# A change to a kernel

A Trainium2 kernel in raw Bass. Each change is traced through the code before it is run; then its result is given, and at the end why.

## The inputs

From the reference program:

~~~python
kernel_name = 'mk_decoder_postln_d1_seqx_r8_d9b96c'
~~~

The reference program's inputs, by name, type and shape:

~~~text
x: float32 [1, 1024, 128]
ctx_1024: float32 [1, 6404, 128]
L0_attn_U: float32 [128, 32]
L0_xattn_Wq: float32 [128, 128]
L0_xattn_bq: float32 [128]
L0_xattn_Wk: float32 [128, 128]
L0_xattn_bk: float32 [128]
L0_xattn_Wv: float32 [128, 128]
L0_xattn_bv: float32 [128]
L0_xattn_Wo: float32 [128, 128]
L0_xattn_bo: float32 [128]
L0_ffn_clip_x: float32 [1]
L0_ffn_clip_down: float32 [1]
L0_ffn_w_gate: float32 [352, 128]
L0_ffn_w_up: float32 [352, 128]
L0_ffn_w_down: float32 [128, 352]
~~~

## The kernel

This version passes the check below. Parts that the changes do not touch are left out, as marked.

~~~python
import math
from contextlib import ExitStack
import concourse.bass as bass
from concourse import mybir
F32 = mybir.dt.float32
BF16 = mybir.dt.bfloat16
I32 = mybir.dt.int32
ALU = mybir.AluOpType
ACT = mybir.ActivationFunctionType
AX = mybir.AxisListType
P = 128
D = 128
R = 32
T = 1024
TQ = T // P
HQ = 512
S = 6404
NT = -(-S // P)
LAST = S - (NT - 1) * P
CT = 3
NC = NT // CT
CK = CT * P
H = 16
DH = D // H
G = 4
NG = H // G
R2 = 2
G2 = G // R2
KR = 59
W2 = P // R2
K_LOAD = 16 * 3 * R2
Q_LOAD = 16 * 4 * R2
BU = 3
KS = 4
BPC = CT * G // BU
NP = 8
VPC = 4
AHEAD = 5
V_AHEAD = 2 * VPC
DVE_ROWS = 5
PHASES = NG * (T // HQ)
LAST_UNITS = (CT - 1) * G + 1
LAST_BPC = LAST_UNITS // BU
BPP = (NC - 1) * BPC + LAST_BPC
BLOCKS = PHASES * BPP
I = 352
IT = -(-I // P)
ISPANS = [(P, 0, 2), (I - 2 * P, 2, 3)]
EPS = 1e-5
QMAX = 127.0
ROUND = 1.5 * 2.0 ** 23
SCORE_LIMIT = 60.0
ROUNDED = 1.0 + 2.0 ** -7
SCALE = float(DH) ** -0.5
LOG2E = math.log2(math.e)
QSCALE = SCALE * LOG2E
EW = 512
EH = EW // 2
E_BLOCK = BPC - 2
E_UNITS = NC - 2
# ... lines 61 to 63 left out
E_MIN = -116.0
E_STEPS = 10
E_TAKEN = 4
assert NT == NC * CT and 2 * BPC == NP and NC % KS == 1 and NG % KS == 0 and LAST <= P // G
assert LAST_UNITS % BU == 0 and LAST_BPC == 3 and BLOCKS % NP == 0
def decoder_layer(nc, x, ctx_in, U, Wq, bq, Wk, bk, Wv, bv, Wo, bo, clip_x, clip_down,
                  w_gate, w_up, w_down, out, score_limit=SCORE_LIMIT):
    stack = ExitStack()
    with stack:
        def sb(name, shape, dt=F32):
            return stack.enter_context(nc.sbuf_tensor(name, shape, dt))
        def sem(name):
            return stack.enter_context(nc.semaphore(name))
        k_parts_dram = nc.dram_tensor("k_parts_dram", [NC, 3, P, CK], BF16, kind="Internal")
        q_parts_dram = nc.dram_tensor("q_parts_dram", [2, 3, P, HQ], BF16, kind="Internal")
        shift_dram = nc.dram_tensor("shift_dram", [2, NG, 3, G, HQ], BF16, kind="Internal")
        ps = stack.enter_context(nc.psum_tensor("ps", [P, 8, 512], F32))
        ACC = [6, 7]
# ... lines 82 to 86 left out
        eps_col = sb("eps_col", [P, 1])
# ... lines 88 to 92 left out
        wk_turned = sb("wk_turned", [D, D])
        wv_sb = sb("wv_sb", [D, D])
# ... lines 95 to 100 left out
        clips = sb("clips", [P, 2])
        sig = sb("sig", [P, 2])
# ... lines 103 to 111 left out
        mean_var = sb("mean_var", [P, TQ, 2])
        rstd = sb("rstd", [P, TQ])
# ... lines 114 to 116 left out
        x1_bo = sb("x1_bo", [P, TQ, D])
        x2 = sb("x2", [P, TQ, D])
        ctx_nat = sb("ctx_nat", [P, 4, CT, D])
        ctx_t = sb("ctx_t", [P, 2, CK])
        bias_rows = sb("bias_rows", [2, D])
        bias_turned = sb("bias_turned", [2, D])
        k_parts = sb("k_parts", [P, 4, 3, CK], BF16)
        q_parts = sb("q_parts", [P, 2, 3, HQ], BF16)
# ... lines 125 to 132 left out
        q_op = sb("q_op", [P, 2, G2, HQ], BF16)
# ... lines 134 to 174 left out
        x_loaded, u_loaded, w_loaded, ffn_w_loaded = (
            sem("x_loaded"), sem("u_loaded"), sem("w_loaded"), sem("ffn_w_loaded"))
# ... lines 177 to 187 left out
        res_ready, var_ready, std_ready, shift_ready = (
            sem("res_ready"), sem("var_ready"), sem("std_ready"), sem("shift_ready"))
        x1_dve, x1_act, x1_turned = sem("x1_dve"), sem("x1_act"), sem("x1_turned")
        x1_t_dve, x1_t_act = sem("x1_t_dve"), sem("x1_t_act")
        q_made, q_hi_ready, q_r_ready, q_mid_ready = (
            sem("q_made"), sem("q_hi_ready"), sem("q_r_ready"), sem("q_mid_ready"))
        sig_ready, bo_turned, bv_ready, bo_ready = (
            sem("sig_ready"), sem("bo_turned"), sem("bv_ready"), sem("bo_ready"))
        kq_ready, bound_made = sem("kq_ready"), sem("bound_made")
        ctx_turned, ctx_t_ready = sem("ctx_turned"), sem("ctx_t_ready")
        k_projected, v_projected = sem("k_projected"), sem("v_projected")
        k_hi_ready, k_r_ready, k_mid_ready = sem("k_hi_ready"), sem("k_r_ready"), sem("k_mid_ready")
        k_parts_ready, k_abs_ready = sem("k_parts_ready"), sem("k_abs_ready")
        v_ready_dve, v_ready_act, v_ready = sem("v_ready_dve"), sem("v_ready_act"), sem("v_ready")
        k_parts_written = [sem(f"k_parts_written{i}") for i in range(4)]
        q_parts_ready = [sem("q_parts_ready0"), sem("q_parts_ready1")]
        q_parts_written = [sem("q_parts_written0"), sem("q_parts_written1")]
        zero_shift_written, shift_written = sem("zero_shift_written"), sem("shift_written")
        flag_ready = sem("flag_ready")
        k_loaded = [sem(f"k_loaded{i}") for i in range(KS)]
        q_loaded = [sem("q_loaded0"), sem("q_loaded1")]
        v_staged = sem("v_staged")
        scores_done, probs_ready, values_done = sem("scores_done"), sem("probs_ready"), sem("values_done")
        acc_step, e_step, e_probs = sem("acc_step"), sem("e_step"), sem("e_probs")
# ... lines 212 to 218 left out
        class Chain:
            def __init__(self, engine, semaphore):
                self.engine, self.semaphore, self.count = engine, semaphore, 0
            def step(self, instruction):
                self.count += 1
                instruction.then_inc(self.semaphore, 1)
                self.engine.wait_ge(self.semaphore, self.count)
        x_rows = x.rearrange("a (p j) d -> (a p) j d", j=TQ)
        out_rows = out.rearrange("a (p j) d -> (a p) j d", j=TQ)
        ctx_flat = ctx_in.rearrange("a s d -> (a s) d")
        ctx_rows = ctx_flat[0:(NT - 1) * P, :].rearrange("(p j) d -> p j d", j=NT - 1)
        def row_bc(ap):
            v = ap.rearrange("(a n) -> a n", a=1)
            return bass.AP(v.tensor, v.offset, [[0, P], [1, ap.shape[0]]])
        def e_count(ph, c):
            return ph * E_UNITS + max(c - 1, 0) + 1
        def e_low(ap):
            return ap.bitcast(mybir.dt.int16).rearrange("p (t w) -> p t w", w=2)[:, :, 0]
        def turn_bank(n):
            return 4 if n <= TQ or n % 2 == 0 else 0
        def k_bank(n):
            return 5 if n <= TQ or n % 2 == 0 else 1
        def v_bank(n):
            return 6 if n <= TQ or n % 2 == 0 else 7
        def before(n):
            return n - 1 if n <= TQ else n - 2
        def wait_values_copied(engine, n):
            if n % 2:
                engine.wait_ge(v_ready_dve, n // 2 + 1)
            else:
                engine.wait_ge(v_ready_act, n // 2 + 1)
        block = stack.enter_context(nc.Block())
        def load_k(sp, slot, chunk, group, signal, counter=None, count=None):
            src = k_parts_dram[chunk, 0, group, :]
            rows = P // (NG * R2)
            starts = [[sp.snap(src.offset + n * (P * CK) + r * (rows * CK)) for r in range(R2)]
                      for n in range(3)]
            if counter is not None:
                sp.wait_ge(counter, count)
            for r in range(R2):
                for part, (a, copies) in enumerate(((0, 3), (24, 3), (48, 1))):
                    sp.dma_start(k_op[W2 * r + a:W2 * r + a + DH * copies, slot, :, :
                                      ].rearrange("p i t -> p (i t)"),
                                 bass.AP(src.tensor, starts[part][r],
                                         [[G2 * CK, DH], [0, copies], [1, G2 * CK]])
                                 ).then_inc(signal, 16)
        Q_PARTS = ((0, 3), (24, 3), (48, 1), (56, 3))
        def load_q(sp, slot, half, group_rows, group, signal, counter=None, count=None, only=None):
            src = q_parts_dram[half, 0, group_rows, :]
            rows = P // (NG * R2)
            starts = [sp.snap(src.offset + r * (rows * HQ)) for r in range(R2)]
            if counter is not None:
                sp.wait_ge(counter, count)
            for r in range(R2):
                for n, (a, parts) in enumerate(Q_PARTS):
                    if only is not None and only != r * len(Q_PARTS) + n:
                        continue
                    if a < 56:
                        sp.dma_start(q_op[W2 * r + a:W2 * r + a + DH * parts, slot, :, :
                                          ].rearrange("p i t -> p (i t)"),
                                     bass.AP(src.tensor, starts[r],
                                             [[G2 * HQ, DH], [P * HQ, parts], [1, G2 * HQ]])
                                     ).then_inc(signal, 16)
                        continue
                    sp.dma_start(q_op[W2 * r + a:W2 * r + a + parts, slot, :, :].rearrange("p i t -> p (i t)"),
                                 shift_dram[half, group, :, G2 * r:G2 * r + G2, :].rearrange("j i t -> j (i t)")
                                 ).then_inc(signal, 16)
# ... lines 286 to 343 left out
        def _(sp):
# ... lines 345 to 359 left out
            def store_k(n):
                sp.wait_ge(k_parts_ready, n + 1)
                sp.dma_start(k_parts_dram[n].rearrange("a p t -> p a t"), k_parts[:, n % 4]
                             ).then_inc(k_parts_written[n % 4], 16)
            def store_q(half):
                sp.wait_ge(q_parts_ready[half], 1)
                sp.dma_start(q_parts_dram[half].rearrange("a p t -> p a t"), q_parts[:, half]
                             ).then_inc(q_parts_written[half], 16)
            for n in range(4):
                load_ctx(n)
            for w, n in ((w_gate, 0), (w_up, 1)):
                for rows, a, b in ISPANS:
                    sp.dma_start(w_gu[0:rows, n, a:b, :],
                                 w[a * P:a * P + rows * (b - a), :].rearrange("(k p) h -> p k h", p=rows)
                                 ).then_inc(ffn_w_loaded, 16)
            sp.dma_start(w_dn[:], w_down).then_inc(ffn_w_loaded, 16)
            for j, clip in enumerate((clip_x, clip_down)):
                sp.dma_start(clips[:, j:j + 1], row_bc(clip)).then_inc(ffn_w_loaded, 16)
            sp.dma_start(wo_sb[:], Wo).then_inc(wo_loaded, 16)
            sp.dma_start(bo_bc[:], row_bc(bo)).then_inc(wo_loaded, 16)
# ... lines 380 to 392 left out
                        sp.wait_ge(consts_ready, 1)
                    sp.wait_ge(k_parts_written[c], 16)
                    load_k(sp, c, c, slice(0, 32), k_loaded[c])
            for n in range(NC - 6, NC - 3):
                store_k(n)
            store_q(0)
            sp.wait_ge(zero_shift_written, 16)
            sp.wait_ge(q_parts_written[0], 16)
            load_q(sp, 0, 0, slice(0, 32), 0, q_loaded[0])
            for n in range(NC - 3, NC):
                store_k(n)
            store_q(1)
            sp.wait_ge(q_parts_written[1], 16)
            def all_written():
                for slot in range(4):
                    sp.wait_ge(k_parts_written[slot], 16 * len(range(slot, NC, 4)))
# ... lines 409 to 420 left out
                def load(slot, before, chunk, group):
                    load_k(sp, slot, chunk, slice(32 * group, 32 * group + 32), k_loaded[slot],
                           scores_done, before + AHEAD)
# ... lines 424 to 443 left out
        def _(pool):
# ... lines 445 to 470 left out
            pool.memset(v_all[:, :, :, DH:DH + 1], 1.0)
            def lower_parts(n):
                pool.wait_ge(k_r_ready, n + 1)
                pool.tensor_copy(k_parts[:, n % 4, 1, :], kr[:, n % 4, :]).then_inc(k_mid_ready, 1)
                pool.wait_ge(k_mid_ready, n + 1)
                pool.tensor_tensor(k_parts[:, n % 4, 2, :], kr[:, n % 4, :], k_parts[:, n % 4, 1, :],
                                   ALU.subtract).then_inc(k_parts_ready, 1)
# ... lines 478 to 480 left out
            pool.tensor_copy(ident_bf[:], ident[:])
            pool.memset(ones_row[:], 1.0)
            pool.memset(q_op[:], 0.0).then_inc(consts_ready, 1)
            for n in range(2, NC - 2):
                lower_parts(n)
            pool.wait_ge(q_r_ready, 2)
            pool.tensor_copy(q_parts[:, 1, 1, :], qr[:, 1, :]).then_inc(q_mid_ready, 1)
            pool.wait_ge(q_mid_ready, 2)
            pool.tensor_tensor(q_parts[:, 1, 2, :], qr[:, 1, :], q_parts[:, 1, 1, :], ALU.subtract
                               ).then_inc(q_parts_ready[1], 1)
            lower_parts(NC - 2)
            lower_parts(NC - 1)
# ... lines 493 to 495 left out
            pool.tensor_tensor(
                x1_bo[:], x1[:],
                bass.AP(bo_bc[:].tensor, bo_bc[:].offset, [list(bo_bc[:].ap[0]), [0, TQ], [1, D]]),
                ALU.add).then_inc(x1_bo_ready, 1)
            wait_values_copied(pool, NC - 1)
            wait_values_copied(pool, NC - 2)
# ... lines 502 to 506 left out
            def stage(slot, m, tile, head):
                pool.wait_ge(v_ready, 1)
                pool.wait_ge(values_done, m * VPC + VPC)
                pool.tensor_copy(
                    v_op[:, slot].rearrange("p j (h d) -> p j h d", h=G),
                    v_all[:, bass.ds(tile, CT), head:head + G, :]).then_inc(v_staged, 1)
            def powers(ph, c):
                pool.wait_ge(e_step, E_STEPS * (e_count(ph, c) - 1) + 2)
                pool.tensor_scalar(e_pow[:], e_low(e_t[:]), float(2 ** 23), float(EXP2_LEAD),
                                   ALU.mult, ALU.add).then_inc(e_pow_ready, 1)
            for ph in range(PHASES):
                for c in range(NC):
# ... lines 519 to 523 left out
        def _(act):
# ... lines 525 to 529 left out
            act.dma_start(bias_rows[1:2, :], bq.rearrange("(a n) -> a n", a=1)).then_inc(w_loaded, 16)
            act.dma_start(wv_sb[:], Wv).then_inc(w_loaded, 16)
            act.dma_start(wq_sb[:], Wq).then_inc(w_loaded, 16)
            act.preload_act_table(ACT.Exp)
            act.wait_ge(x_turned, 2)
            act.activation(x_t[:, HQ:T], ps[:, 1, :], ACT.Copy).then_inc(x_t_act, 1)
            act.wait_ge(y_made, 1)
            act.activation(y_rhs[R:2 * R, :], ps[R:2 * R, 2, :], ACT.Square)
            act.wait_ge(y_made, 2)
            act.activation(y_rhs[3 * R:P, :], ps[3 * R:P, 3, :], ACT.Square).then_inc(y_ready_act, 1)
            def turn_ctx(n):
                act.wait_ge(ctx_turned, n + 1)
                if n >= 2:
                    act.wait_ge(v_projected, n - 1)
                act.activation(ctx_t[:, n % 2, :], ps[:, turn_bank(n), 0:CK], ACT.Copy
                               ).then_inc(ctx_t_ready, 1)
            def first_part(n):
                act.wait_ge(k_projected, n + 1)
                if n == 0:
                    act.wait_ge(bias_ready, 1)
                if n >= 4:
                    act.wait_ge(k_parts_written[n % 4], 16 * (n // 4))
                    act.wait_ge(k_abs_ready, n - 3)
                act.activation(k_parts[:, n % 4, 0, :], ps[:, k_bank(n), 0:CK], ACT.Identity,
                               bias=bias_cols[:, 0:1]).then_inc(k_hi_ready, 1)
            def copy_values(n):
                act.wait_ge(v_projected, n + 1)
                act.activation(v_all[:, n * CT:n * CT + CT, :, 0:DH],
                               ps[:, v_bank(n), 0:CK].rearrange("p (j h d) -> p j h d", j=CT, d=DH),
                               ACT.Copy).then_inc(v_ready_act, 1)
            turn_ctx(0)
            act.wait_ge(neg_n_ready, 1)
# ... lines 562 to 567 left out
                if j % 2 == 0:
                    copy_values(j)
                turn_ctx(j + 1)
            act.wait_ge(ffn_w_loaded, FFN_LOADS)
            act.activation(sig[:], clips[:], ACT.Exp, scale=-1.0).then_inc(sig_ready, 1)
            act.wait_ge(attn_o_done, 1)
            act.activation(o_t[:, 0:HQ], ps[:, 2, :], ACT.Copy).then_inc(o_t_act, 1)
            first_part(8)
            copy_values(8)
            turn_ctx(9)
            act.preload_act_table(ACT.Sqrt)
            first_part(9)
            turn_ctx(10)
            first_part(10)
            copy_values(10)
            turn_ctx(11)
            first_part(11)
            turn_ctx(12)
            act.wait_ge(var_ready, 1)
            act.activation(rstd[:], mean_var[:, :, 1], ACT.Sqrt, bias=eps_col[:]).then_inc(std_ready, 1)
            first_part(12)
            act.wait_ge(shift_ready, 1)
            for j in range(TQ // 2, TQ):
                last = act.activation(x1[:, j, :], res[:, j, :], ACT.Identity,
                                      scale=rstd[:, j:j + 1], bias=shift[:, j:j + 1])
            last.then_inc(x1_act, 1)
            copy_values(12)
            turn_ctx(13)
            act.wait_ge(x1_turned, 1)
            act.activation(x_t[:, 0:HQ], ps[:, 2, :], ACT.Copy).then_inc(x1_t_act, 1)
            first_part(13)
            def first_query_part(half):
                act.wait_ge(q_made, half + 1)
                act.activation(q_parts[:, half, 0, :], ps[:, 2 + half, :], ACT.Identity,
                               bias=bias_cols[:, 1:2]).then_inc(q_hi_ready, 1)
            first_query_part(0)
            act.preload_act_table(ACT.Exp)
            turn_ctx(14)
            first_part(14)
            copy_values(14)
            first_query_part(1)
            turn_ctx(15)
            turn_ctx(16)
            first_part(15)
            first_part(16)
            copy_values(16)
            act.wait_ge(k_parts_ready, NC)
            def exponentials(b, count, columns=BU * 512):
                act.wait_ge(scores_done, count)
                bank = BU * (b % 2)
                act.activation(probs[:, b % NP].rearrange("p u t -> p (u t)")[:, 0:columns],
                               ps[:, bank:bank + BU, :].rearrange("p u t -> p (u t)")[:, 0:columns],
                               ACT.Exp, scale=1.0 / LOG2E).then_inc(probs_ready, 1)
            def shared(s):
                return BU * 512 - EW if s == E_BLOCK else BU * 512
# ... lines 623 to 637 left out
            def norm(signal, target):
                act.wait_ge(dve_tail, signal)
                for j in range(DVE_ROWS, TQ):
                    last = act.activation(target[:, j, :], res[:, j, :], ACT.Identity,
                                          scale=rstd[:, j:j + 1], bias=shift[:, j:j + 1])
                return last
            act.wait_ge(dve_tail, TAIL_VAR2)
            act.activation(rstd[:], mean_var[:, :, 1], ACT.Sqrt, bias=eps_col[:]).then_inc(act_tail, 1)
            norm(TAIL_NORM2, x2).then_inc(act_tail, 1)
            act.preload_act_table(ACT.Silu)
# ... lines 648 to 667 left out
        def spread(dve, js):
            for j in js:
                last = dve.bn_stats(stats[:, j, :], res[:, j, :])
            return last
        def moments(dve):
            for j in range(TQ):
                last = dve.bn_aggr(mean_var[:, j, :], stats[:, j, :])
            return last
        def normalise(dve, target, js):
            for j in js:
                last = dve.tensor_scalar(target[:, j, :], res[:, j, :], mean_var[:, j, 0:1],
                                         rstd[:, j:j + 1], ALU.subtract, ALU.mult)
            return last
        @block.vector
        def _(dve):
# ... lines 683 to 705 left out
            def second_part(n):
                dve.wait_ge(k_hi_ready, n + 1)
                if n >= 4:
                    dve.wait_ge(k_parts_ready, n - 3)
                dve.scalar_tensor_tensor(out=kr[:, n % 4, :], in0=ps[:, k_bank(n), 0:CK],
                                         scalar=bias_cols[:, 0:1], in1=k_parts[:, n % 4, 0, :],
                                         op0=ALU.add, op1=ALU.subtract).then_inc(k_r_ready, 1)
            def absolute(n):
                dve.wait_ge(k_hi_ready, n + 1)
                dve.tensor_reduce(k_abs[:, n:n + 1], k_parts[:, n % 4, 0, :], AX.X, ALU.max,
                                  apply_absolute_value=True).then_inc(k_abs_ready, 1)
            def copy_values(n):
                dve.wait_ge(v_projected, n + 1)
                dve.tensor_copy(v_all[:, n * CT:n * CT + CT, :, 0:DH],
                                ps[:, v_bank(n), 0:CK].rearrange("p (j h d) -> p j h d", j=CT, d=DH)
                                ).then_inc(v_ready_dve, 1)
# ... lines 722 to 770 left out
            def residual(half):
                dve.wait_ge(o_turned, half + 1)
                for j in range(4 * half, 4 * half + 4):
                    last = dve.scalar_tensor_tensor(out=res[:, j, :],
                                                    in0=ps[:, 2 + half, P * (j % 4):P * (j % 4) + P],
                                                    scalar=attn_rden[:, j:j + 1], in1=x_nat[:, j, :],
                                                    op0=ALU.mult, op1=ALU.add)
                last.then_inc(res_ready, 1)
                dve.wait_ge(res_ready, half + 1)
                return spread(dve, range(4 * half, 4 * half + 4))
            residual(0)
            second_part(9)
            copy_values(9)
            chain.step(residual(1))
            moments(dve).then_inc(var_ready, 1)
            second_part(10)
            absolute(8)
            second_part(11)
            copy_values(11)
            dve.wait_ge(std_ready, 1)
            dve.wait_ge(var_ready, 1)
            chain.step(dve.reciprocal(rstd[:], rstd[:]))
            dve.scalar_tensor_tensor(out=shift[:], in0=mean_var[:, :, 0], scalar=-1.0, in1=rstd[:],
                                     op0=ALU.mult, op1=ALU.mult).then_inc(shift_ready, 1)
            normalise(dve, x1, range(TQ // 2)).then_inc(x1_dve, 1)
            second_part(12)
            for n in range(9, 12):
                absolute(n)
            dve.wait_ge(x1_turned, 2)
            dve.tensor_copy(x_t[:, HQ:T], ps[:, 3, :]).then_inc(x1_t_dve, 1)
            absolute(12)
            second_part(13)
            def second_query_part(half):
                dve.wait_ge(q_hi_ready, half + 1)
                dve.scalar_tensor_tensor(out=qr[:, half, :], in0=ps[:, 2 + half, :],
                                         scalar=bias_cols[:, 1:2], in1=q_parts[:, half, 0, :],
                                         op0=ALU.add, op1=ALU.subtract).then_inc(q_r_ready, 1)
            def absolute_query(half):
                dve.wait_ge(q_hi_ready, half + 1)
                return dve.tensor_reduce(q_abs[:, half:half + 1], q_parts[:, half, 0, :], AX.X, ALU.max,
                                         apply_absolute_value=True)
            second_query_part(0)
            dve.wait_ge(q_r_ready, 1)
            dve.tensor_copy(q_parts[:, 0, 1, :], qr[:, 0, :]).then_inc(q_mid_ready, 1)
            dve.wait_ge(q_mid_ready, 1)
            dve.tensor_tensor(q_parts[:, 0, 2, :], qr[:, 0, :], q_parts[:, 0, 1, :], ALU.subtract
                              ).then_inc(q_parts_ready[0], 1)
            copy_values(13)
            second_part(14)
            absolute(13)
            second_query_part(1)
            absolute_query(0)
            absolute(14)
            chain.step(absolute_query(1))
            second_part(15)
            second_part(16)
            absolute(15)
            absolute(16)
            dve.wait_ge(k_abs_ready, NC)
            dve.tensor_reduce(kq_max[:, 0:1], k_abs[:], AX.X, ALU.max)
            chain.step(dve.tensor_reduce(kq_max[:, 1:2], q_abs[:], AX.X, ALU.max))
            dve.tensor_tensor(kq_max[:, 2:3], kq_max[:, 0:1], kq_max[:, 1:2], ALU.mult
                              ).then_inc(kq_ready, 1)
            copy_values(15)
            dve.wait_ge(bound_made, 1)
            chain.step(dve.tensor_reduce(bound[:, 0:H],
                                         ps[0:1, 2, 0:D].rearrange("p (x d i) -> p x i d", d=DH, i=G2),
# ... lines 838 to 841 left out
            dve.wait_ge(bo_turned, 1)
            dve.tensor_tensor(bo_bc[:], bo_bc[:], ps[:, 3, 0:D], ALU.add).then_inc(bo_ready, 1)
            dve.wait_ge(sig_ready, 1)
            chain.step(dve.tensor_scalar(sig[:], sig[:], 1.0, None, ALU.add))
            chain.step(dve.reciprocal(sig[:], sig[:]))
# ... lines 847 to 850 left out
            def add_acc(ph):
                dve.wait_ge(values_done, V_AHEAD + VPC * NC * (ph + 1))
                acc_chain.step(dve.tensor_copy(acc_sb[:], ps[:, ACC[0], :]))
                acc_chain.step(dve.tensor_tensor(acc_sb[:], acc_sb[:], ps[:, ACC[1], :], ALU.add))
# ... lines 855 to 897 left out
            def turn_acc():
                acc_chain.step(dve.transpose(acc_t[:].rearrange("p n d -> p (n d)"), acc_sb[:]))
                acc_chain.step(dve.reciprocal(att_rden[:], acc_t[:, :, DH]))
                acc_chain.step(dve.tensor_tensor(
                    acc_t[:, :, 0:DH], acc_t[:, :, 0:DH],
                    bass.AP(att_rden[:].tensor, att_rden[:].offset,
                            [list(att_rden[:].ap[0]), [1, HQ // R], [0, DH]]), ALU.mult))
# ... lines 905 to 947 left out
            def norm(std, target):
                dve.wait_ge(act_tail, std)
                chain.step(dve.reciprocal(rstd[:], rstd[:]))
                dve.scalar_tensor_tensor(out=shift[:], in0=mean_var[:, :, 0], scalar=-1.0, in1=rstd[:],
                                         op0=ALU.mult, op1=ALU.mult).then_inc(dve_tail, 1)
                normalise(dve, target, range(DVE_ROWS)).then_inc(dve_tail, 1)
# ... lines 954 to 956 left out
            def global_scale(column, signal):
                dve.wait_ge(pe_tail, signal)
                dve.tensor_reduce(gmax_row[:, column:column + 1], ps[0:1, 2, 0:P], AX.X, ALU.max
                                  ).then_inc(dve_tail, 1)
                dve.wait_ge(pe_tail, signal + 1)
                chain.step(dve.tensor_scalar(act_s[:, 2 * column:2 * column + 1], ps[:, 2, P:P + 1],
                                             sig[:, column:column + 1], None, ALU.mult))
                dve.reciprocal(act_s[:, 2 * column + 1:2 * column + 2],
                               act_s[:, 2 * column:2 * column + 1]).then_inc(dve_tail, 1)
# ... lines 966 to 1018 left out
        def _(pe):
# ... lines 1020 to 1024 left out
            for half in range(2):
                for j in range(4 * half, 4 * half + 4):
                    last = pe.transpose(ps[:, half, P * (j % 4):P * (j % 4) + P], x_nat[:, j, :], ident[:])
                last.then_inc(x_turned, 1)
            def turn(n):
                pe.wait_ge(ctx_loaded[n % 4], 16 * (n // 4 + 1) + (16 if n == NC - 1 else 0))
                if n and n != TQ + 1:
                    pe.wait_ge(ctx_t_ready, before(n) + 1)
                for j in range(CT):
                    last = pe.transpose(ps[:, turn_bank(n), P * j:P * j + P], ctx_nat[:, n % 4, j, :],
                                        ident[:])
                last.then_inc(ctx_turned, 1)
            def project_keys(n):
                pe.wait_ge(ctx_t_ready, n + 1)
                if n and n != TQ + 1:
                    pe.wait_ge(k_r_ready, before(n) + 1)
                pe.matmul(ps[:, k_bank(n), 0:CK], wk_turned[:], ctx_t[:, n % 2, :],
                          start=True, stop=True).then_inc(k_projected, 1)
            def project_values(n):
                if n and n != TQ + 1:
                    wait_values_copied(pe, before(n))
                for j in range(CT):
                    last = pe.matmul(ps[:, v_bank(n), P * j:P * j + P],
                                     ctx_t[:, n % 2, P * j:P * j + P], wv_sb[:], start=True, stop=True)
                last.then_inc(v_projected, 1)
            pe.wait_ge(u_loaded, 16)
            for half, ready in ((0, x_t_dve), (1, x_t_act)):
                pe.wait_ge(ready, 1)
                pe.matmul(ps[:, 2 + half, :], u_sb[:].rearrange("p a r -> p (a r)"),
                          x_t[:, HQ * half:HQ * half + HQ], start=True, stop=True).then_inc(y_made, 1)
            turn(0)
            pe.wait_ge(w_turned, 2 * R2)
            pe.transpose(ps[:, 5, 0:2], bias_turned[:], ident[0:2, 0:2]).then_inc(bias_made, 1)
            pe.wait_ge(y_ready_act, 1)
# ... lines 1059 to 1065 left out
            def distances(j):
                if j == TQ // 2:
                    pe.wait_ge(y_ready_dve, 2)
                if j:
                    pe.wait_ge(attn_e_ready, j)
                for half in range(2):
                    a = 2 * R * half
                    last = pe.matmul(ps[:, half, :], y_lhs[a:a + 2 * R, P * j:P * j + P],
                                     y_rhs[a:a + 2 * R, :], start=True, stop=True)
                last.then_inc(dist_done, 1)
            def attend(j):
                pe.wait_ge(attn_e_ready, j + 1)
                if j == 0:
                    pe.wait_ge(y_ready_dve, 2)
                for b in range(2):
                    last = pe.matmul(ps[:, 2 + b, :], x_nat[:, j, :], attn_e[:, j, HQ * b:HQ * b + HQ],
                                     start=(j == 0), stop=(j == TQ - 1), skip_group_check=True)
                if j == TQ - 1:
                    last.then_inc(attn_o_done, 1)
# ... lines 1085 to 1091 left out
                project_values(j)
                turn(j + 1)
                attend(j)
            project_keys(8)
            project_values(8)
            turn(9)
            pe.wait_ge(o_t_act, 1)
            pe.wait_ge(o_t_dve, 1)
            for half in range(2):
                for j in range(4 * half, 4 * half + 4):
                    last = pe.transpose(ps[:, 2 + half, P * (j % 4):P * (j % 4) + P],
                                        o_t[:, P * j:P * j + P], ident[:])
                last.then_inc(o_turned, 1)
            for n in range(9, 13):
                project_keys(n)
                project_values(n)
                turn(n + 1)
            for half, ready in ((0, x1_dve), (1, x1_act)):
                pe.wait_ge(ready, 1)
                for j in range(4 * half, 4 * half + 4):
                    last = pe.transpose(ps[:, 2 + half, P * (j % 4):P * (j % 4) + P], x1[:, j, :], ident[:])
                last.then_inc(x1_turned, 1)
            project_keys(13)
            def project_queries(half, ready):
                pe.wait_ge(ready, 1)
                pe.matmul(ps[:, 2 + half, :], wq_turned[:], x_t[:, HQ * half:HQ * half + HQ],
                          start=True, stop=True).then_inc(q_made, 1)
            pe.wait_ge(w_turned, 3 * R2)
            project_queries(0, x1_t_act)
            project_values(13)
            turn(14)
            project_keys(14)
            project_values(14)
            project_queries(1, x1_t_dve)
            turn(15)
            turn(16)
            project_keys(15)
            project_keys(16)
            project_values(15)
            project_values(16)
            pe.wait_ge(bv_ready, 1)
            pe.wait_ge(wo_loaded, 16 * 3)
            pe.wait_ge(q_r_ready, 2)
            pe.matmul(ps[:, 3, 0:D], bv_sq[:], wo_sb[:], start=True, stop=True).then_inc(bo_turned, 1)
            pe.wait_ge(kq_ready, 1)
            pe.transpose(ps[0:1, 2, 0:P], kq_max[:, 2:3], ident[:]).then_inc(bound_made, 1)
# ... lines 1138 to 1146 left out
            with pe.If(pe.value_load(flag[0:1, 0:1]) > 0):
                general_shift_pe(pe)
                pe.wait_ge(g_q_loaded, Q_LOAD * (2 * NG + 1))
                pe.wait_ge(g_k_loaded, K_LOAD * (2 * NG * NC + 1))
            pe.wait_ge(k_hi_ready, NC)
            pe.wait_ge(k_r_ready, NC)
            def score(kslot, q, bank, j, k, a):
                i, r = divmod(k, R2)
                return pe.matmul(ps[a:a + P // G, bank, :],
                                 k_op[W2 * r:W2 * r + KR, kslot, i, P * j + a:P * j + a + P // G],
                                 q_op[W2 * r:W2 * r + KR, q, i, :], start=True, stop=True,
                                 skip_group_check=True)
# ... lines 1159 to 1172 left out
            def values(slot, first_block, j, last_chunk, count=1, first=False, a=0, b=HQ):
                packed = last_chunk and j == CT - 1
                for k in range(G):
                    block, u = divmod(j * G + (0 if packed else k), BU)
                    for h in range(R2):
                        if packed and h != k // G2:
                            continue
                        last = pe.matmul(ps[32 * k:32 * k + DH + 1, ACC[h], a:b],
                                         v_op[W2 * h:W2 * h + W2, slot, j, (DH + 1) * k:(DH + 1) * (k + 1)],
                                         probs[W2 * h:W2 * h + W2, (first_block + block) % NP, u, a:b],
                                         start=first, stop=True, skip_group_check=True)
                last.then_inc(values_done, count)
            def chunk(ph, c, i=None, reach=0):
                m = ph * NC + c
                q = ph % 2
                f = ph * BPP + c * BPC
                def at(count, step):
                    return count if i is None else pe.to_reg(i * (reach * step) + count)
                def wait(signal, count):
                    if i is not None:
                        pe.wait_ge(consts_ready, 1)
                    pe.wait_ge(signal, count)
                for s in range(LAST_BPC if c == NC - 1 else BPC):
                    if s == 0 and c:
                        wait(e_step, at(E_STEPS * (e_count(ph, c - 1) - 1) + E_TAKEN,
                                        E_STEPS))
                    wait(probs_ready, at(f + s + 1, BPC))
                    scores(m % KS, q, ph, c == NC - 1, s)
                    if s == 2 and m + 1 < PHASES * NC:
                        wait(k_loaded[(m + 1) % KS], at(K_LOAD * ((m + 1) // KS + 1), K_LOAD // KS))
                    if m == 0:
                        continue
                    slot = 1 - m % 2
                    if s == 0:
                        wait(v_staged, at(m, 1))
                    if c == 0:
                        if s < CT:
                            values(slot, f - LAST_BPC, s, True, count=2 if s == 1 else 1)
                    elif c == NC - 1:
                        if s == 2:
                            pe.wait_ge(e_probs, 2 * e_count(ph, c - 1))
                        values(slot, f - BPC, s, False, count=2 if s == 1 else 1)
                    elif c == 1:
                        if s == 1 and ph:
                            pe.wait_ge(acc_step, ACC_STEPS * (ph - 1) + 2)
                        if s == 3:
                            pe.wait_ge(e_probs, 2 * e_count(ph, 0))
                        if s:
                            values(slot, f - BPC, s - 1, False, count=2 if s == 2 else 1, first=s == 1)
                    elif s == 0:
                        values(slot, f - BPC, 0, False)
                    elif s == 3:
                        wait(e_probs, at(2 * e_count(ph, c - 1), 2))
                        values(slot, f - BPC, 2, False)
                    else:
                        values(slot, f - BPC, 1, False, a=(s - 1) * (HQ // 2), b=s * (HQ // 2))
            pe.wait_ge(k_loaded[0], K_LOAD)
            for ph in range(PHASES):
                pe.wait_ge(q_loaded[ph % 2], Q_LOAD * (ph // 2 + 1))
                chunk(ph, 0)
                chunk(ph, 1)
                with pe.Fori(0, (NC - 5) // KS) as i:
# ... lines 1235 to 1238 left out
            def project_out(half):
                for st in range(4):
                    j = 4 * half + st
                    last = pe.matmul(ps[:, WO_BANKS[half], P * st:P * st + P],
                                     o_t[:, P * j:P * j + P], wo_sb[:], start=True, stop=True)
                last.then_inc(pe_tail, 1)
# ... lines 1245 to 1254 left out
            last.then_inc(pe_tail, 1)
            pe.matmul(ps[:, 4, 0:D], ones_sq[:], dn_diag[:], start=True, stop=True).then_inc(pe_tail, 1)
            wt = ps[:, 5, :].bitcast(BF16)
            for rows, a, b in ISPANS:
# ... lines 1259 to 1281 left out
            def spread_max(column, at, first):
                pe.wait_ge(dve_tail, at)
                pe.transpose(ps[0:1, 2, 0:P], gmax[:, column:column + 1], ident[:]).then_inc(pe_tail, 1)
                pe.wait_ge(dve_tail, at + 1)
                pe.matmul(ps[:, 2, P:P + 1], ones_row[:], gmax_row[:, first:first + 1], start=True,
                          stop=True).then_inc(pe_tail, 1)
# ... lines 1288 to 1309 left out
W_LOADS = 16 * 5
FFN_LOADS = 16 * 7
ACC_STEPS = 5
LAST_ACC = ACC_STEPS * (PHASES - 1) + 2
TAIL_WO, TAIL_ACC_T, TAIL_ATT_T = (1, 6), 2, 5
TAIL_DN_BC, TAIL_W_T, TAIL_MAX2, TAIL_GU, TAIL_MAX3, TAIL_DOWN = 3, 4, 7, 9, 15, 17
WO_BANKS = [2, 6]
TAIL_VAR2, TAIL_NORM2, TAIL_X2, TAIL_GM2, TAIL_S2, TAIL_XQ = 4, 7, 8, 9, 11, 12
TAIL_GU_FREE = 12
TAIL_GM3, TAIL_S3, TAIL_HQ, TAIL_VAR3, TAIL_NORM3, TAIL_OUT = 16, 18, 19, 22, 23, 24
ACT_STD2, ACT_X2, ACT_XR, ACT_SILU, ACT_HR, ACT_STD3, ACT_OUT = 2, 3, 4, 5, 8, 10, 11
_INS = ['x', 'ctx_1024', 'L0_attn_U', 'L0_xattn_Wq', 'L0_xattn_bq', 'L0_xattn_Wk', 'L0_xattn_bk',
        'L0_xattn_Wv', 'L0_xattn_bv', 'L0_xattn_Wo', 'L0_xattn_bo', 'L0_ffn_clip_x',
        'L0_ffn_clip_down', 'L0_ffn_w_gate', 'L0_ffn_w_up', 'L0_ffn_w_down']
def kernel(**inputs):
# ... lines 1325 to 1330 left out
    for name in _INS:
        a = _np.ascontiguousarray(inputs[name])
        arrays[f"in_{name}_dram"] = a
        args.append(nc.dram_tensor(f"in_{name}_dram", a.shape, _mybir.dt.from_np(a.dtype),
                                   kind="ExternalInput").ap())
    args.append(nc.dram_tensor("out_0_dram", (1, T, D), F32, kind="ExternalOutput").ap())
# ... lines 1337 to 1340 left out
~~~

## The check

Each version is built for the chip and then run in the instruction-level simulator with its race detector on. The run must end, and the outputs must be finite and agree with the reference within bounds. A version can fail by a data race, a semaphore race, a deadlock, NaN or inf, wrong values, a read of memory that it has not written, or a refusal by the build. The simulator fills memory that was never written with NaN and refuses most reads of bytes that still belong to an earlier tile.

## Change 1, to the kernel above

~~~diff
--- before.py
+++ after.py
@@ -30,6 +30,7 @@
 W2 = P // R2
 K_LOAD = 16 * 3 * R2
 Q_LOAD = 16 * 4 * R2
+Q_FIRST = 16 * 7 * R2
 BU = 3
 KS = 4
 BPC = CT * G // BU
@@ -117,7 +118,7 @@
         x1_bo = sb("x1_bo", [P, TQ, D])
         x2 = sb("x2", [P, TQ, D])
         ctx_nat = sb("ctx_nat", [P, 4, CT, D])
-        ctx_t = sb("ctx_t", [P, 2, CK])
+        ctx_t = sb("ctx_t", [P, 3, CK])
         bias_rows = sb("bias_rows", [2, D])
         bias_turned = sb("bias_turned", [2, D])
         k_parts = sb("k_parts", [P, 4, 3, CK], BF16)
@@ -205,7 +206,7 @@
         zero_shift_written, shift_written = sem("zero_shift_written"), sem("shift_written")
         flag_ready = sem("flag_ready")
         k_loaded = [sem(f"k_loaded{i}") for i in range(KS)]
-        q_loaded = [sem("q_loaded0"), sem("q_loaded1")]
+        q_loaded, q_first_loaded = [sem("q_loaded0"), sem("q_loaded1")], sem("q_first_loaded")
         v_staged = sem("v_staged")
         scores_done, probs_ready, values_done = sem("scores_done"), sem("probs_ready"), sem("values_done")
         acc_step, e_step, e_probs = sem("acc_step"), sem("e_step"), sem("e_probs")
@@ -242,11 +243,13 @@
             return 6 if n <= TQ or n % 2 == 0 else 7
         def before(n):
             return n - 1 if n <= TQ else n - 2
+        def by_dve(n):
+            return n < TQ and n % 2 == 1
         def wait_values_copied(engine, n):
-            if n % 2:
-                engine.wait_ge(v_ready_dve, n // 2 + 1)
+            if by_dve(n):
+                engine.wait_ge(v_ready_dve, sum(by_dve(i) for i in range(n + 1)))
             else:
-                engine.wait_ge(v_ready_act, n // 2 + 1)
+                engine.wait_ge(v_ready_act, sum(not by_dve(i) for i in range(n + 1)))
         block = stack.enter_context(nc.Block())
         def load_k(sp, slot, chunk, group, signal, counter=None, count=None):
             src = k_parts_dram[chunk, 0, group, :]
@@ -393,12 +396,27 @@
                         sp.wait_ge(consts_ready, 1)
                     sp.wait_ge(k_parts_written[c], 16)
                     load_k(sp, c, c, slice(0, 32), k_loaded[c])
-            for n in range(NC - 6, NC - 3):
+            def place_q(part, ready, count):
+                sp.wait_ge(ready, count)
+                for r in range(R2):
+                    for a in (0, 24, 48) if part == 0 else (0, 24):
+                        rows = q_op[W2 * r:W2 * r + 1, 0, :, :]
+                        pitch = rows.ap[0][0]
+                        copies = 3 if a < 48 else 1
+                        first = a + (part if a < 48 else 0)
+                        sp.dma_start(bass.AP(rows.tensor, rows.offset + first * pitch,
+                                             [[copies * pitch, DH], [HQ, G2], [1, HQ]]),
+                                     q_parts[16 * r:16 * r + 16, 0, part, :]).then_inc(q_first_loaded, 16)
+            for n in range(NC - 6, NC - 5):
+                store_k(n)
+            place_q(0, q_hi_ready, 1)
+            place_q(1, q_mid_ready, 1)
+            place_q(2, q_parts_ready[0], 1)
+            for n in range(NC - 5, NC - 3):
                 store_k(n)
             store_q(0)
             sp.wait_ge(zero_shift_written, 16)
             sp.wait_ge(q_parts_written[0], 16)
-            load_q(sp, 0, 0, slice(0, 32), 0, q_loaded[0])
             for n in range(NC - 3, NC):
                 store_k(n)
             store_q(1)
@@ -481,7 +499,11 @@
             pool.tensor_copy(ident_bf[:], ident[:])
             pool.memset(ones_row[:], 1.0)
             pool.memset(q_op[:], 0.0).then_inc(consts_ready, 1)
-            for n in range(2, NC - 2):
+            for n in range(2, 9):
+                lower_parts(n)
+            pool.wait_ge(var_ready,1)
+            pool.tensor_scalar(rstd[:], mean_var[:, :, 1], EPS, -0.5, ALU.add, ALU.pow).then_inc(std_ready,1)
+            for n in range(9, NC - 2):
                 lower_parts(n)
             pool.wait_ge(q_r_ready, 2)
             pool.tensor_copy(q_parts[:, 1, 1, :], qr[:, 1, :]).then_inc(q_mid_ready, 1)
@@ -539,9 +561,9 @@
             act.activation(y_rhs[3 * R:P, :], ps[3 * R:P, 3, :], ACT.Square).then_inc(y_ready_act, 1)
             def turn_ctx(n):
                 act.wait_ge(ctx_turned, n + 1)
-                if n >= 2:
-                    act.wait_ge(v_projected, n - 1)
-                act.activation(ctx_t[:, n % 2, :], ps[:, turn_bank(n), 0:CK], ACT.Copy
+                if n >= 3:
+                    act.wait_ge(v_projected, n - 2)
+                act.activation(ctx_t[:, n % 3, :], ps[:, turn_bank(n), 0:CK], ACT.Copy
                                ).then_inc(ctx_t_ready, 1)
             def first_part(n):
                 act.wait_ge(k_projected, n + 1)
@@ -568,49 +590,49 @@
                 if j % 2 == 0:
                     copy_values(j)
                 turn_ctx(j + 1)
-            act.wait_ge(ffn_w_loaded, FFN_LOADS)
-            act.activation(sig[:], clips[:], ACT.Exp, scale=-1.0).then_inc(sig_ready, 1)
             act.wait_ge(attn_o_done, 1)
             act.activation(o_t[:, 0:HQ], ps[:, 2, :], ACT.Copy).then_inc(o_t_act, 1)
+            turn_ctx(9)
             first_part(8)
             copy_values(8)
-            turn_ctx(9)
-            act.preload_act_table(ACT.Sqrt)
+            turn_ctx(10)
             first_part(9)
-            turn_ctx(10)
+            copy_values(9)
+            turn_ctx(11)
             first_part(10)
-            copy_values(10)
-            turn_ctx(11)
-            first_part(11)
-            turn_ctx(12)
-            act.wait_ge(var_ready, 1)
-            act.activation(rstd[:], mean_var[:, :, 1], ACT.Sqrt, bias=eps_col[:]).then_inc(std_ready, 1)
-            first_part(12)
             act.wait_ge(shift_ready, 1)
             for j in range(TQ // 2, TQ):
                 last = act.activation(x1[:, j, :], res[:, j, :], ACT.Identity,
                                       scale=rstd[:, j:j + 1], bias=shift[:, j:j + 1])
             last.then_inc(x1_act, 1)
-            copy_values(12)
-            turn_ctx(13)
+            turn_ctx(12)
+            first_part(11)
+            copy_values(10)
             act.wait_ge(x1_turned, 1)
             act.activation(x_t[:, 0:HQ], ps[:, 2, :], ACT.Copy).then_inc(x1_t_act, 1)
-            first_part(13)
+            copy_values(11)
             def first_query_part(half):
                 act.wait_ge(q_made, half + 1)
                 act.activation(q_parts[:, half, 0, :], ps[:, 2 + half, :], ACT.Identity,
                                bias=bias_cols[:, 1:2]).then_inc(q_hi_ready, 1)
+            turn_ctx(13)
             first_query_part(0)
-            act.preload_act_table(ACT.Exp)
+            first_part(12)
+            first_query_part(1)
             turn_ctx(14)
+            copy_values(12)
+            first_part(13)
+            turn_ctx(15)
+            copy_values(13)
             first_part(14)
-            copy_values(14)
-            first_query_part(1)
-            turn_ctx(15)
             turn_ctx(16)
             first_part(15)
             first_part(16)
+            copy_values(14)
+            copy_values(15)
             copy_values(16)
+            act.wait_ge(ffn_w_loaded, FFN_LOADS)
+            act.activation(sig[:], clips[:], ACT.Exp, scale=-1.0).then_inc(sig_ready, 1)
             act.wait_ge(k_parts_ready, NC)
             def exponentials(b, count, columns=BU * 512):
                 act.wait_ge(scores_done, count)
@@ -776,30 +798,23 @@
                                                     scalar=attn_rden[:, j:j + 1], in1=x_nat[:, j, :],
                                                     op0=ALU.mult, op1=ALU.add)
                 last.then_inc(res_ready, 1)
-                dve.wait_ge(res_ready, half + 1)
-                return spread(dve, range(4 * half, 4 * half + 4))
             residual(0)
+            residual(1)
             second_part(9)
-            copy_values(9)
-            chain.step(residual(1))
+            dve.wait_ge(res_ready, 2)
+            chain.step(spread(dve, range(TQ)))
             moments(dve).then_inc(var_ready, 1)
-            second_part(10)
-            absolute(8)
-            second_part(11)
-            copy_values(11)
-            dve.wait_ge(std_ready, 1)
             dve.wait_ge(var_ready, 1)
-            chain.step(dve.reciprocal(rstd[:], rstd[:]))
+            dve.wait_ge(std_ready,1)
             dve.scalar_tensor_tensor(out=shift[:], in0=mean_var[:, :, 0], scalar=-1.0, in1=rstd[:],
                                      op0=ALU.mult, op1=ALU.mult).then_inc(shift_ready, 1)
             normalise(dve, x1, range(TQ // 2)).then_inc(x1_dve, 1)
-            second_part(12)
-            for n in range(9, 12):
-                absolute(n)
+            second_part(10)
+            absolute(8)
             dve.wait_ge(x1_turned, 2)
             dve.tensor_copy(x_t[:, HQ:T], ps[:, 3, :]).then_inc(x1_t_dve, 1)
-            absolute(12)
-            second_part(13)
+            second_part(11)
+            absolute(9)
             def second_query_part(half):
                 dve.wait_ge(q_hi_ready, half + 1)
                 dve.scalar_tensor_tensor(out=qr[:, half, :], in0=ps[:, 2 + half, :],
@@ -815,15 +830,18 @@
             dve.wait_ge(q_mid_ready, 1)
             dve.tensor_tensor(q_parts[:, 0, 2, :], qr[:, 0, :], q_parts[:, 0, 1, :], ALU.subtract
                               ).then_inc(q_parts_ready[0], 1)
-            copy_values(13)
+            second_part(12)
+            absolute(10)
+            second_query_part(1)
+            second_part(13)
+            absolute(11)
+            absolute_query(0)
+            absolute(12)
             second_part(14)
             absolute(13)
-            second_query_part(1)
-            absolute_query(0)
-            absolute(14)
             chain.step(absolute_query(1))
             second_part(15)
-            second_part(16)
+            absolute(14)
             absolute(15)
             absolute(16)
             dve.wait_ge(k_abs_ready, NC)
@@ -831,7 +849,7 @@
             chain.step(dve.tensor_reduce(kq_max[:, 1:2], q_abs[:], AX.X, ALU.max))
             dve.tensor_tensor(kq_max[:, 2:3], kq_max[:, 0:1], kq_max[:, 1:2], ALU.mult
                               ).then_inc(kq_ready, 1)
-            copy_values(15)
+            second_part(16)
             dve.wait_ge(bound_made, 1)
             chain.step(dve.tensor_reduce(bound[:, 0:H],
                                          ps[0:1, 2, 0:D].rearrange("p (x d i) -> p x i d", d=DH, i=G2),
@@ -1038,14 +1056,14 @@
                 pe.wait_ge(ctx_t_ready, n + 1)
                 if n and n != TQ + 1:
                     pe.wait_ge(k_r_ready, before(n) + 1)
-                pe.matmul(ps[:, k_bank(n), 0:CK], wk_turned[:], ctx_t[:, n % 2, :],
+                pe.matmul(ps[:, k_bank(n), 0:CK], wk_turned[:], ctx_t[:, n % 3, :],
                           start=True, stop=True).then_inc(k_projected, 1)
             def project_values(n):
                 if n and n != TQ + 1:
                     wait_values_copied(pe, before(n))
                 for j in range(CT):
                     last = pe.matmul(ps[:, v_bank(n), P * j:P * j + P],
-                                     ctx_t[:, n % 2, P * j:P * j + P], wv_sb[:], start=True, stop=True)
+                                     ctx_t[:, n % 3, P * j:P * j + P], wv_sb[:], start=True, stop=True)
                 last.then_inc(v_projected, 1)
             pe.wait_ge(u_loaded, 16)
             for half, ready in ((0, x_t_dve), (1, x_t_act)):
@@ -1092,9 +1110,8 @@
                 project_values(j)
                 turn(j + 1)
                 attend(j)
+            turn(9)
             project_keys(8)
-            project_values(8)
-            turn(9)
             pe.wait_ge(o_t_act, 1)
             pe.wait_ge(o_t_dve, 1)
             for half in range(2):
@@ -1102,31 +1119,39 @@
                     last = pe.transpose(ps[:, 2 + half, P * (j % 4):P * (j % 4) + P],
                                         o_t[:, P * j:P * j + P], ident[:])
                 last.then_inc(o_turned, 1)
-            for n in range(9, 13):
+            project_values(8)
+            for n in range(9, 11):
+                turn(n + 1)
                 project_keys(n)
                 project_values(n)
-                turn(n + 1)
+            turn(12)
+            project_keys(11)
             for half, ready in ((0, x1_dve), (1, x1_act)):
                 pe.wait_ge(ready, 1)
                 for j in range(4 * half, 4 * half + 4):
                     last = pe.transpose(ps[:, 2 + half, P * (j % 4):P * (j % 4) + P], x1[:, j, :], ident[:])
                 last.then_inc(x1_turned, 1)
-            project_keys(13)
+            project_values(11)
             def project_queries(half, ready):
                 pe.wait_ge(ready, 1)
                 pe.matmul(ps[:, 2 + half, :], wq_turned[:], x_t[:, HQ * half:HQ * half + HQ],
                           start=True, stop=True).then_inc(q_made, 1)
+            turn(13)
             pe.wait_ge(w_turned, 3 * R2)
             project_queries(0, x1_t_act)
-            project_values(13)
-            turn(14)
+            project_keys(12)
+            project_queries(1, x1_t_dve)
+            project_values(12)
+            for n in range(13, 14):
+                turn(n + 1)
+                project_keys(n)
+                project_values(n)
+            turn(15)
             project_keys(14)
-            project_values(14)
-            project_queries(1, x1_t_dve)
-            turn(15)
             turn(16)
             project_keys(15)
             project_keys(16)
+            project_values(14)
             project_values(15)
             project_values(16)
             pe.wait_ge(bv_ready, 1)
@@ -1228,7 +1253,10 @@
                         values(slot, f - BPC, 1, False, a=(s - 1) * (HQ // 2), b=s * (HQ // 2))
             pe.wait_ge(k_loaded[0], K_LOAD)
             for ph in range(PHASES):
-                pe.wait_ge(q_loaded[ph % 2], Q_LOAD * (ph // 2 + 1))
+                if ph == 0:
+                    pe.wait_ge(q_first_loaded, Q_FIRST)
+                else:
+                    pe.wait_ge(q_loaded[ph % 2], Q_LOAD * ((ph + 1) // 2))
                 chunk(ph, 0)
                 chunk(ph, 1)
                 with pe.Fori(0, (NC - 5) // KS) as i:
~~~

### Trace

1. Hunks in order.
- `Q_FIRST = 16*7*R2` = 224, a new count.
- `ctx_t` goes from 2 to 3 slots (+1536 bytes per partition).
- New semaphore `q_first_loaded`.
- `by_dve` changes the counts of `wait_values_copied` (`v_ready_dve`, `v_ready_act`).
- SP: `place_q` writes `q_op` slot 0 straight from `q_parts`; the first `load_q` of half 0 is gone.
- Pool: `rstd` by add and pow after `var_ready`, increments `std_ready`.
- ACT: `turn_ctx` modulo 3, new order, Sqrt removed, `sig` moved late, value copies 8 to 16 all here.
- DVE: both residuals first, reciprocal removed, `second_part`/`absolute` reordered, copies 9, 11, 13, 15 removed.
- PE: `ctx_t` modulo 3, reordered turns and projections, new query waits per phase.

2. Values. NT=51, NC=17, TQ=8, PHASES=8. `by_dve` holds for 1, 3, 5, 7. ACT copies 0, 2, 4, 6, 8, 9, ..., 16, so 13 increments. `project_values(10)` waits for copy 8: count 5, the fifth ACT copy. n=13 waits for copy 11: count 8. n=16 waits for copy 14: count 11. ACT's order 8, 9, 10, 11, 12, 13, 14, 15, 16 agrees with each count.

3. Does Pool still know about DVE's copies? Both its waits, for 16 and 15, now fall on `v_ready_act` (13 and 12). `project_values(8)` waits on `v_ready_dve` 4 (`before(8)`=7). Later `v_projected` reaches 17, ACT's copy 16 waits for it, and Pool waits for that copy. The chain DVE, PE, ACT, Pool orders all four DVE copies before staging.

4. `ctx_t` slot reuse. `turn_ctx(n)` overwrites the data of n-3 and waits `v_projected >= n-2`, which is `project_values(n-3)`. PE issues keys before values for every n: keys 14, 15, 16 precede values 14, 15, 16. The skill's TensorE page says matmuls complete in program order. Slot 1 holds 13, then 16: `turn_ctx(16)` waits for 14, after values(13). The slot is free by then.

5. PSUM turn and key banks. `turn(9)` uses bank 0 without a wait, as before; `attend(7)` has waited `attn_e_ready` 8, so the distances in banks 0 and 1 are consumed. `turn(10)` needs `ctx_t_ready` 9, `turn(15)` 14, `turn(16)` 15. Keys of 11 need `k_r_ready` 10, keys of 16 need 15. Each covers the previous reader of the same bank.

6. Banks 2 and 3. O transposes write both; the residuals read both. The x1 transposes wait `x1_dve` and `x1_act`, both after `res_ready` 2 on DVE. ACT copies bank 2 after `x1_turned` 1, DVE bank 3 after 2. Queries follow `x1_t_act` and `x1_t_dve`. The `bo_turned` matmul in bank 3 waits `q_r_ready` 2; the bound transpose in bank 2 waits `kq_ready`. No two engines meet in one bank there.

7. Could the new order deadlock? Walk it.
- PE turn(9), keys(8), O transposes (ACT's `o_t_act` is earlier), values(8). ACT: turn_ctx(9), first_part(8), copy 8, turn_ctx(10).
- PE turn(10), keys/values(9), turn(11), keys/values(10), turn(12). keys(11) needs `k_r_ready` 10, from DVE's second_part(9) after the residuals; that needs ACT's first_part(9), which is earlier.
- DVE moments, Pool pow, DVE shift. ACT after first_part(10) waits `shift_ready`; DVE needs no ACT step later than first_part(9) for it. x1 transposes follow.
- values(11) needs copy 9, done. ACT: turn_ctx(12), first_part(11), copy 10, x_t, copy 11, turn_ctx(13), with turn(13) issued after values(11). queries(0) needs `x1_t_act`, earlier on ACT.

8. Continue. keys(12) needs second_part(10), which DVE runs before `x1_turned`. first_part(12) needs `k_abs_ready` 9: absolute(8) precedes the x_t copy. values(12) needs copy 10, turn(14) needs turn_ctx(12), keys(13) needs turn_ctx(13) and second_part(11). first_part(13) needs 10 absolutes: absolute(9) is done. keys(14) needs turn_ctx(14) and second_part(12). first_part(14) needs 11: absolute(10) precedes second_part(13). keys(15) needs second_part(13); first_part(15) needs absolute(11). keys(16) needs turn_ctx(16) and second_part(14); first_part(16) needs 13: absolute(12) precedes second_part(14). absolute(16) waits `k_hi_ready` 17, which does not need second_part(15). second_part(16) after `kq_ready` is needed by PE only at `k_r_ready` NC, and by nothing before the bound transpose. No cycle.

9. Stores. first_part(15) needs store 11, first_part(16) needs store 12. Store 12 follows `place_q`, whose waits are met by first_query_part(0) and DVE's half-0 chain, both before first_part(12)'s successors. Pool: var_ready sits after lower_parts(8), and second_part(8), in unseen lines, precedes the printed DVE residuals since PE needs `k_r_ready` 9 with second_part(9) printed first. `load_ctx` partly unseen; the last loads precede store 11 and need at most turn(12), while store 10 needs second_part(10). Nothing closes a loop on what is printed.

10. Pool pow. `mean_var` is read after `var_ready` 1, on the last bn_aggr of the in-order queue. (var+EPS)^-0.5 is already the reciprocal, so removing DVE's reciprocal is right. DVE waits `std_ready` before `shift` and normalise; ACT reads `rstd` after `shift_ready`. Operands are SBUF fp32. The skill does not say whether pow runs on GpSimd; some risk remains.

11. DVE read-after-write. bn_stats waits `res_ready` 2; `chain.step(spread...)` guards the aggregation; `var_ready` is waited for. `chain` counts itself, so one step fewer shifts nothing. `q_abs` is covered by `chain.step(absolute_query(1))`, `k_abs` by `k_abs_ready` 17.

12. `place_q` layout. `load_q` puts row 16r+2d+i of part p at 64r+a+3d+p (a=0, 24) and part 0 at 64r+48+d. `place_q` uses first = a+part, step 3 partitions, 8 of them, then [512,2],[1,512]; the source runs over 16 rows in order 2d+i. The same mapping. For a=48 the step is 1. The partition comes from dim 0 alone, as the DMA page asks; 8192 elements each side. A step of 3 partitions in dim 0 is new; the one-row rule there is stated for compute engines.

13. Rows 56 to 58 formerly received the zero shift. Are they unwritten? `pool.memset(q_op[:], 0.0)` gives zeros, and SP waited `consts_ready` before the `load_k` calls. PE inherits that through `q_first_loaded`. Same value.

14. Counts. Per r: 3+2+2 = 7 DMAs, times 2, times 16 = 224 = Q_FIRST. Phase 2 waits `q_loaded[0]` 1 load, 4: 2, 6: 3; phase 1 waits `q_loaded[1]` 1, 7: 4. All match one fewer load in slot 0. `q_mid_ready` 1: Pool's increment needs `q_r_ready` 2, which DVE issues after its own wait on `q_mid_ready` 1, so no ambiguity.

15. `general_shift_sp` is partly unseen; any wait on `q_loaded[0]` inside it cannot be judged. `sig` moved after copy 16: DVE waits `sig_ready` only after `bo_turned`, and ACT needs nothing from DVE beyond that point first.

16. Weighing: no fault followed to an end. The riskiest new access is the strided SBUF write into `q_op` slot 0, closed by `pe.wait_ge(q_first_loaded, Q_FIRST)` and the `consts_ready` wait. Residual risk: pow on Pool, the partition step of 3, unseen lines. The forecast is that it passes.

Verdict before the run: it passes the check (chance of passing: 82 in 100).

### Result

The version was refused by the build.

~~~text
AssertionError: tensor_scalar on nc.gpsimd: op0=add and op1=pow must each be one of bypass, add, subtract, mult, max, min, is_equal, is_gt, is_ge, is_le, is_lt, the Pool engine's TENSOR_SCALAR op set (neuron-cc: NCC_IXCG966 "Instruction engine check failed (Pool)"; a bit-vector op pair is a Vector-engine-only form there, NCC_IBIR766). not_equal and the bit-vector ops run on nc.vector.tensor_scalar; divide, pow, mod and abs_max on neither engine's tensor_scalar
  line 1365, in kernel: decoder_layer(nc, *args)
  line 461, in decoder_layer: @block.gpsimd
  line 505, in _: pool.tensor_scalar(rstd[:], mean_var[:, :, 1], EPS, -0.5, ALU.add, ALU.pow).then_inc(std_ready,1)
~~~

## Trying a fix

The build refuses `pool.tensor_scalar(rstd[:], mean_var[:, :, 1], EPS, -0.5, ALU.add, ALU.pow)`, line 505 of `decoder_layer`: pow is outside the Pool set, and the message says that it runs on neither engine's tensor_scalar, so moving the line to DVE does not help. Step 10 of the trace left this as a risk only. The change used the line to replace both ACT's Sqrt with bias `eps_col` and DVE's reciprocal. A repair has to supply (var + EPS)^-0.5 with one increment of `std_ready`. The Sqrt goes back on ACT, after `first_part(10)` and before its wait for `shift_ready`; later it would deadlock with DVE's `std_ready` wait. DVE's reciprocal returns, with the two table preloads. No other printed line uses pow.

~~~diff
--- before.py
+++ after.py
@@ -500,9 +500,5 @@
             pool.memset(ones_row[:], 1.0)
             pool.memset(q_op[:], 0.0).then_inc(consts_ready, 1)
-            for n in range(2, 9):
-                lower_parts(n)
-            pool.wait_ge(var_ready,1)
-            pool.tensor_scalar(rstd[:], mean_var[:, :, 1], EPS, -0.5, ALU.add, ALU.pow).then_inc(std_ready,1)
-            for n in range(9, NC - 2):
+            for n in range(2, NC - 2):
                 lower_parts(n)
             pool.wait_ge(q_r_ready, 2)
@@ -601,4 +597,8 @@
             turn_ctx(11)
             first_part(10)
+            act.preload_act_table(ACT.Sqrt)
+            act.wait_ge(var_ready, 1)
+            act.activation(rstd[:], mean_var[:, :, 1], ACT.Sqrt, bias=eps_col[:]).then_inc(std_ready, 1)
+            act.preload_act_table(ACT.Exp)
             act.wait_ge(shift_ready, 1)
             for j in range(TQ // 2, TQ):
@@ -806,5 +806,6 @@
             moments(dve).then_inc(var_ready, 1)
             dve.wait_ge(var_ready, 1)
-            dve.wait_ge(std_ready,1)
+            dve.wait_ge(std_ready, 1)
+            chain.step(dve.reciprocal(rstd[:], rstd[:]))
             dve.scalar_tensor_tensor(out=shift[:], in0=mean_var[:, :, 0], scalar=-1.0, in1=rstd[:],
                                      op0=ALU.mult, op1=ALU.mult).then_inc(shift_ready, 1)
~~~

No pow is left, and `std_ready` still gets one increment. DVE reaches `var_ready` after `second_part(9)` and both residuals, which need nothing that ACT issues after `first_part(10)`, so the Sqrt closes no cycle. `chain` counts its own extra step, and it orders the reciprocal before `shift`. The refusal stopped the build before the rest could run, so the three `ctx_t` slots, the `place_q` writes with a step of three partitions and unseen waits remain the risk. A pass is likely. Chance of passing: 80 in 100.

The patched version passed the check.

The run confirms that the build accepts the patched version and that it passes the simulator's check; it was not run on a chip. The patch cures the fault for the check. It gives up the root on Pool: ACT waits for `var_ready` again, and DVE issues the reciprocal. The new slots, `place_q` and the new order stay. No run tested the two `preload_act_table` lines alone, so neither is proven to be needed.

## Why change 1 failed

The rule comes from the message: the builder holds both ops of a Pool `tensor_scalar` to a fixed list, and one op outside it refuses the whole instruction, whatever its waits, counts and operand memory. Before the change the root and the reciprocal were separate instructions, an ACT activation and DVE's `reciprocal`, so neither met this list.

On a chip. The build refuses this version, so no program exists and nothing reaches a chip.

The trace in hindsight. Step 10 met the deciding line. It checked the algebra, the waits and the memory, and left the legality of the op open. Step 16 ranked the strided `q_op` write as the riskiest new access and put pow among the residual risks.

The printed code gave a warning. The only other Pool `tensor_scalar` in the printed lines, in `powers`, uses `ALU.mult, ALU.add`, and the kernel before the change reached the root through ACT's Sqrt. `ALU.pow` appears nowhere else in the printed kernel. That is a hint and not the rule, but it was enough to rank this op first and lower the chance of passing.

The counts of steps 2 and 14 hold: 13 ACT copies, waits of 5, 8 and 11, and `Q_FIRST` = 224. The patched version keeps the `ctx_t`, `place_q` and ordering changes, and it passed the check.

To carry over. When a change moves arithmetic onto Pool's `tensor_scalar`, check each ALU op against the set that this engine accepts before checking waits and counts. `pow` is refused there, and by the message on the Vector engine's `tensor_scalar` as well.
